# A change to a kernel

A Trainium2 kernel in raw Bass. Each change is traced through the code before it is run; then its result is given, and at the end why.

## The inputs

From the reference program:

~~~python
kernel_name = 'mk_xattn_ffn_d2_seqx_r8_640e4c'
~~~

The reference program's inputs, by name, type and shape:

~~~text
x: float32 [2, 256, 512]
ctx_4096: float32 [2, 512, 512]
mask_1x1xSxS2_ff0: float32 [1, 1, 256, 512]
L0_xattn_x1_scale: float32 [1]
L0_xattn_x1_zp: float32 [1]
L0_xattn_x2_scale: float32 [1]
L0_xattn_x2_zp: float32 [1]
L0_ffn_w_gate: float32 [1376, 512]
L0_ffn_w_up: float32 [1376, 512]
L0_ffn_w_down: float32 [512, 1376]
L1_xattn_q_proj_w: float32 [4096, 512]
L1_xattn_k_proj_w: float32 [1024, 512]
L1_xattn_v_proj_w: float32 [1024, 512]
L1_xattn_o_proj_w: float32 [512, 4096]
L1_xattn_q_norm_w: float32 [128]
L1_xattn_k_norm_w: float32 [128]
L1_ffn_router_w: float32 [512, 16]
L1_ffn_router_b: float32 [16]
L1_ffn_router_bias: float32 [16]
L1_ffn_ew1: float32 [16, 512, 128]
L1_ffn_eb1: float32 [16, 128]
L1_ffn_ew2: float32 [16, 512, 128]
L1_ffn_eb2: float32 [16, 128]
L1_ffn_ew3: float32 [16, 128, 512]
L1_ffn_eb3: float32 [16, 512]
L1_ffn_sw1: float32 [512, 256]
L1_ffn_sb1: float32 [256]
L1_ffn_sw2: float32 [512, 256]
L1_ffn_sb2: float32 [256]
L1_ffn_sw3: float32 [256, 512]
L1_ffn_sb3: float32 [512]
~~~

## The kernel

This version passes the check below. Parts that the changes do not touch are left out, as marked.

~~~python
import concourse.bass as bass
from concourse import mybir
from contextlib import ExitStack
F32 = mybir.dt.float32
F16 = mybir.dt.float16
BF16 = mybir.dt.bfloat16
ALU = mybir.AluOpType
ACT = mybir.ActivationFunctionType
AX = mybir.AxisListType
P = 128
B, SQ, D = 2, 256, 512
SKV = 512
TOK, KV = B * SQ, B * SKV
NT = TOK // P
KD = D // P
MT = KV // P
F = 1376
FT = (F + P - 1) // P
QB = 32
NCH = 3 * FT
H, HK, DH = 32, 8, 128
R = H // HK
NE, NS, INTER = 16, 2, 128
EX = NE + NS
EPS = 1e-5
MAGIC = 12582912.0
QMAX = 65535.0
TINY = 1e-12
SX = 16.0
SW = 64.0
SXW = SX * SW
SINT = 2.0 ** -8
SP = 1024.0
RAW = 3
WS = FT
SC = 4
class Chain:
    def __init__(self, eng, sem):
        self.eng, self.sem, self.n, self.k = eng, sem, 0, 0
    def mark(self, ins):
        ins.then_inc(self.sem, 1)
        self.n, self.k = self.n + 1, self.k + 1
        return self.n
    def link(self, ins):
        self.eng.wait_ge(self.sem, self.mark(ins))
    def wait(self, value):
        self.eng.wait_ge(self.sem, value)
    def loop(self, lo, hi, per, body):
        base, k = self.n, self.k
        with self.eng.Fori(lo, hi) as i:
            self.n = base + (i - lo) * per
            body(i)
            assert self.k - k == per, (self.k - k, per)
        self.n = base + (hi - lo) * per
def plain_loop(eng, lo, hi, body):
    with eng.Fori(lo, hi) as i:
        body(i)
def held(eng, value):
    return value if isinstance(value, int) else eng.snap(value)
def wait_apart(eng, sem, value, there):
    if not isinstance(value, int):
        eng.compute_val(value)
        eng.wait_ge(*there)
    eng.wait_ge(sem, value)
def block_kernel(nc, x, ctx, ctx_t, quant_par, ident_in, ffn_w, kv_w, mask, norm_w, wq, wo,
                 router_w, router_b, moe_w, moe_b, moe_b3, tri_in, out):
    es = ExitStack()
    with es:
        arena = es.enter_context(nc.sbuf_tensor("arena", [P, 202 * 256], F32))
        def carve(kib, shape, dtype=F32):
# ... lines 71 to 76 left out
            if dtype != F32:
                v = v.bitcast(dtype)
            if len(shape) == 2:
                v = v.rearrange("p (a b) -> p a b", a=shape[0])
            if len(shape) == 3:
                v = v.rearrange("p (a b c) -> p a b c", a=shape[0], b=shape[1])
            return v
        xres = carve(0, (NT, D))
        xn = carve(8, (NT, D))
        xt = [carve(16, (KD, TOK), F16), carve(20, (KD, TOK), F16)]
        ct = [carve(24, (KD, KV), F16), carve(32, (KD, KV), F16)]
        kt = [carve(40, (HK, KV), F16), carve(56, (HK, KV), F16)]
        vv = [carve(72, (MT, HK * DH), F16), carve(88, (MT, HK * DH), F16)]
        ctx_t_raw = carve(88, (KD, KV))
        ctx_raw = carve(150, (MT, D))
        q2 = carve(166, (MT, D), BF16)
        q1 = carve(174, (NT, D), BF16)
        q1t = carve(178, (KD, TOK), BF16)
        wf = [carve(104, (WS, D), F16), carve(115, (WS, D), F16)]
        kw_raw = carve(126, (KD, D))
        kw = [carve(134, (2, KD * D), F16), carve(142, (2, KD * D), F16)]
# ... lines 98 to 101 left out
        deq = carve(200, (1, D))
        sq0 = carve(182, (2, D))
        kn0 = carve(186, (1, D))
        vf = carve(24 - 16, (2, D))
        sig = carve(12, (2, TOK))
# ... lines 107 to 137 left out
        def small(name, shape, dtype=F32):
            return es.enter_context(nc.sbuf_tensor(name, [P] + list(shape), dtype))
# ... lines 140 to 159 left out
        rk = small("rk", [2, R])
# ... lines 161 to 167 left out
        def one(v, i):
            return v[:, bass.ds(i, 1)].squeeze(1) if not isinstance(i, int) else v[:, i]
        def cols(v, a, n):
            return v[:, bass.ds(a, n)]
        ps = es.enter_context(nc.psum_tensor("ps", [P, 8, 512], F32))
        def bank(i):
            return one(ps, i)
        def quarters(v):
            return v.rearrange("p (a b) -> p a b", a=4)
        names = set()
        def sem(name):
            assert name not in names
            names.add(name)
            return es.enter_context(nc.semaphore(name))
# ... lines 182 to 192 left out
        xn_ready, xt_ps, xt_hi, xt_lo = sem("xn_ready"), sem("xt_ps"), sem("xt_hi"), sem("xt_lo")
        ct_hi, ct_lo, kw_sc, kw_hi, kw_lo = sem("ct_hi"), sem("ct_lo"), sem("kw_sc"), sem("kw_hi"), sem("kw_lo")
        k_ps, k_sq, k_ms, k_rs, k_nm, k_t, k_hi, k_lo = (sem("k_ps"), sem("k_sq"), sem("k_ms"), sem("k_rs"),
                                                         sem("k_nm"), sem("k_t"), sem("k_hi"), sem("k_lo"))
        v_ps, v_cp, v_lo = sem("v_ps"), sem("v_cp"), sem("v_lo")
# ... lines 198 to 218 left out
        def split_count(e, k):
            if isinstance(e, int) and e == 0:
                return k + 1
            if k == 2:
                return 3 * e + (5 if not (isinstance(e, int) and e == EX - 1) else 3)
            return 3 * e + k + (1 if isinstance(e, int) and e == 1 else 0)
        @block.sync
        def _(sp):
# ... lines 227 to 231 left out
            def sp_wait(s, value):
                wait_apart(sp, s, value, (in_x, 16))
            def ring(n):
                if not isinstance(n, int) or n >= 1:
                    sp_wait(in_raw, n * 16)
                if not isinstance(n, int) or n >= RAW:
                    sp_wait(w_deq, n - RAW + 1)
                sp.dma_start(one(raw, n % RAW), one(ffn_w, n)).then_inc(in_raw, 16)
            def kw_load(c):
                if c >= 1:
                    sp.wait_ge(kw_lo, c)
                sp.dma_start(kw_raw, kv_w[c]).then_inc(in_kw, 16)
            kw_load(0)
# ... lines 245 to 250 left out
            plain_loop(sp, NCH - FT, NCH, ring)
            sp.wait_ge(v_ps, 2 * MT)
            sp.dma_start(aq_raw[:, 0], wq[0]).then_inc(in_aq, 16)
            sp.dma_start(ao_raw[:, 0], wo[0]).then_inc(in_ao, 16)
# ... lines 255 to 257 left out
            def attention_weights(g):
                sp_wait(aw_lo, g * 8 - 4)
                sp.dma_start(aq_raw[:, 0], wq[bass.ds(g, 1)].squeeze(0)).then_inc(in_aq, 16)
                sp_wait(aw_lo, g * 8)
                sp.dma_start(ao_raw[:, 0], wo[bass.ds(g, 1)].squeeze(0)).then_inc(in_ao, 16)
# ... lines 263 to 272 left out
            def expert_weights(e):
                sp_wait(in_me, e * 16)
                sp_wait(m_lo, split_count(e - 2, 2))
                sp.dma_start(one(me_raw, e % 2), moe_w[bass.ds(e, 1)].squeeze(0)).then_inc(in_me, 16)
# ... lines 277 to 283 left out
        def _(g):
# ... lines 285 to 288 left out
            def rstd(k):
                g.wait_ge(var_ready, k + 1)
                g.tensor_tensor(rs[:, :], ve[:, :], nh[:, 0:NT], ALU.pow).then_inc(rstd_ready, 1)
            rstd(0)
            def kw_split(c):
                g.wait_ge(in_kw, 16 * (c + 1))
                v = kw_raw.rearrange("p a b -> p (a b)")
                if c >= 2:
                    g.wait_ge(k_ps, (c - 1) * MT)
                g.tensor_scalar(v, v, SW, 1.0, ALU.mult, ALU.mult).then_inc(kw_sc, 1)
                g.wait_ge(kw_hi, c + 1)
                g.tensor_tensor(kw[1][:, c % 2], v, kw[0][:, c % 2], ALU.subtract).then_inc(kw_lo, 1)
            kw_split(0)
            rstd(1)
            kw_split(1)
            def k_pow(u):
                g.wait_ge(k_ms, u + 1)
                if not isinstance(u, int) or u >= 2:
                    g.wait_ge(k_nm, u - 1)
                g.tensor_tensor(one(rk, u % 2), one(ss, u % 2), nh[:, 0:R], ALU.pow).then_inc(k_rs, 1)
            k_pow(0)
            k_pow(1)
            plain_loop(g, 2, 2 * MT, k_pow)
            def divide(n):
                g.wait_ge(w_inv, n + 1)
                v = one(raw, n % RAW).rearrange("p (a b) -> p a b", b=QB)
                s = one(dsi, n % SC).unsqueeze(2).broadcast_to([P, D // QB, QB])
                g.tensor_tensor(v, v, s, ALU.mult).then_inc(w_div, 1)
            def scale_back(n):
                g.wait_ge(w_rnd, n + 1)
                v = one(raw, n % RAW).rearrange("p (a b) -> p a b", b=QB)
                s = one(dsc, n % SC).unsqueeze(2).broadcast_to([P, D // QB, QB])
                if not isinstance(n, int) or n >= 1:
                    g.wait_ge(w_t, n)
                g.tensor_tensor(deq[:, 0].rearrange("p (a b) -> p a b", b=QB), v, s, ALU.mult).then_inc(w_deq, 1)
            def weights(lo, hi, extra=None):
                def turn(n):
                    divide(n + 1)
                    scale_back(n)
                    if extra and not (isinstance(n, int) and n == lo):
                        extra(n - lo - 1)
                divide(lo)
                turn(lo)
                plain_loop(g, lo + 1, hi - 1, turn)
                scale_back(hi - 1)
                if extra:
                    extra(hi - 2 - lo)
                    extra(hi - 1 - lo)
            weights(0, FT)
            weights(FT, 2 * FT)
            kw_split(2)
            def v_low(u):
                g.wait_ge(v_cp, u + 1)
                c, m = u // MT, u % MT
                g.tensor_tensor(cols(one(vv[1], m), c * D, D), one(vf, u % 2), cols(one(vv[0], m), c * D, D),
                                ALU.subtract).then_inc(v_lo, 1)
            kw_split(3)
            weights(2 * FT, NCH, v_low)
            plain_loop(g, FT, 2 * MT, v_low)
            rstd(2)
            def attention_split(g_, part, k):
                src = (aq_raw, ao_raw)[part][:, 0, k * D:(k + 1) * D]
                lo, hi = (cols(one(w, g_ % 2), k * D, D) for w in ((aq, ao)[part][1], (aq, ao)[part][0]))
                if k == 0:
                    wait_apart(g, (in_aq, in_ao)[part], (g_ + 1) * 16, (const_g, 2))
                g.tensor_scalar(src, src, SW, 1.0, ALU.mult, ALU.mult).then_inc(aw_sc, 1)
                g.wait_ge(aw_hi, g_ * 8 + part * 4 + k + 1)
                g.tensor_tensor(lo, src, hi, ALU.subtract).then_inc(aw_lo, 1)
            for part in range(2):
                for k in range(4):
                    attention_split(0, part, k)
            def q_pow(u):
                g.wait_ge(a_ms, u + 1)
                g.tensor_tensor(rk[:, 0], ss[:, 0], nh[:, 0:R], ALU.pow).then_inc(a_rs, 1)
            def attention_step(j, s):
                u = 4 * j + s
                for h in range(R):
                    wait_apart(g, a_rd, 4 * u + h + 1, (const_g, 2))
                    g.tensor_scalar(pr[:, h], pr[:, h], rden[:, h:h + 1], SP, ALU.mult, ALU.mult)\
                     .then_inc(a_p, 1)
                if not isinstance(j, int) or u + 1 < HK * NT:
                    q_pow(u + 1)
                if not isinstance(j, int):
                    for i in range(2):
                        attention_split(j + 1, (s - 1) // 2, 2 * ((s - 1) % 2) + i)
            q_pow(0)
            attention_step(0, 0)
            with g.Fori(0, HK - 1) as j:
                for s in range(1, 5):
                    attention_step(j, s)
# ... lines 379 to 397 left out
            expert_split(1, 1, 1)
            def expert_turn(j):
                for s in range(2):
                    expert_split(2 * j + s, s, 0)
                    expert_split(2 * j + s, s, 1)
                    expert_split(2 * j + s - 1, 1 - s, 2)
            expert_turn(1)
            plain_loop(g, 2, EX // 2, expert_turn)
            expert_split(EX - 1, 1, 2)
        @block.scalar
        def _(a):
            def copy(out_, in_, scale=1.0, bias=0.0):
                return a.activation(out_, in_, ACT.Copy, scale=scale, bias=bias)
            a.wait_ge(in_ctt, 16)
            for k in range(KD):
                copy(ct[0][:, k], ctx_t_raw[:, k], SX).then_inc(ct_hi, 1)
            def kw_high(c):
                a.wait_ge(kw_sc, c + 1)
                copy(kw[0][:, c % 2], kw_raw.rearrange("p a b -> p (a b)")).then_inc(kw_hi, 1)
            kw_high(0)
            for k in range(KD):
                a.wait_ge(q1t_ps, k + 1)
                copy(q1t[:, k], bank(k).bitcast(BF16)[:, 0:TOK]).then_inc(q1t_ready, 1)
            kw_high(1)
            def hidden_high(n, scale):
                for k in range(KD):
                    a.wait_ge(xt_ps, KD * n + k + 1)
                    copy(xt[0][:, k], bank(k), scale).then_inc(xt_hi, 1)
            hidden_high(0, 1.0)
            def k_square(u):
                a.wait_ge(k_ps, u + 1)
                if not isinstance(u, int) or u >= 2:
                    a.wait_ge(k_ms, u - 1)
                a.activation(one(sq0, u % 2), bank(4 + u % 2), ACT.Square).then_inc(k_sq, 1)
            def k_high(u):
                a.wait_ge(k_t, u + 1)
                c, m = u // MT, u % MT
                copy(kt[0][:, bass.ds(4 * c, 4), bass.ds(m * P, P)], quarters(bank(6)), nws[:, 1:2]).then_inc(k_hi, 1)
            a.wait_ge(const_v, 3)
            k_square(0)
            k_square(1)
            def k_turn(u):
                k_square(u + 2)
                k_high(u)
            k_turn(0)
            plain_loop(a, 1, 2 * MT - 2, k_turn)
            k_high(2 * MT - 2)
            k_high(2 * MT - 1)
            def weight_high(n, reused=True):
                a.wait_ge(w_t, n + 1)
                if reused:
                    a.wait_ge(f_ps, n - WS + 1)
                copy(one(wf[0], n % WS), bank(2), SW).then_inc(w_hi, 1)
            def tile_out(n, dst, scale):
                a.wait_ge(f_ps, n + 1)
                copy(one(dst, n % FT), bank(n % 2), scale).then_inc(f_cp, 1)
            sx4 = aqp[:, 0, 4:5]
            def up_turn(n):
                weight_high(n + 1, reused=False)
                tile_out(n, up, sx4)
            weight_high(0, reused=False)
            plain_loop(a, 0, FT - 1, up_turn)
            tile_out(FT - 1, up, sx4)
            def quantise(src, j, i, done):
                copy(one(src, i), one(src, i), aqp[:, j, 0:1], MAGIC).then_inc(done, 1)
            weight_high(FT)
            a.wait_ge(par_ready, 2)
            def gate_turn(n):
                weight_high(n + 1)
                tile_out(n, gate, sx4)
                quantise(up, 1, n - FT, u_y)
            plain_loop(a, FT, 2 * FT - 1, gate_turn)
            tile_out(2 * FT - 1, gate, sx4)
            quantise(up, 1, FT - 1, u_y)
            kw_high(2)
            def v_out(u):
                c, m = u // MT, u % MT
                a.wait_ge(v_ps, u + 1)
                copy(cols(one(vv[0], m), c * D, D), bank(4 + u % 2), 1.0 / SW)
                if not isinstance(u, int) or u >= 2:
                    a.wait_ge(v_lo, u - 1)
                copy(one(vf, u % 2), bank(4 + u % 2), 1.0 / SW).then_inc(v_cp, 1)
            kw_high(3)
            def down_turn(n):
                weight_high(n)
                v_out(n - 2 * FT)
            down_turn(2 * FT)
            down_turn(2 * FT + 1)
            plain_loop(a, 2 * FT + 2, NCH, down_turn)
            plain_loop(a, FT, 2 * MT, v_out)
            def gate_front(i):
                quantise(gate, 2, i, g_y)
            def gate_sigmoid(i):
                wait_apart(a, g_dq, i + 1, (in_ctt, 16))
                a.activation(one(sig, i % 2), one(gate, i), ACT.Sigmoid).then_inc(own_a, 1)
                wait_apart(a, own_a, i + 1, (in_ctt, 16))
                copy(one(sig, i % 2), one(sig, i % 2), 65536.0, MAGIC).then_inc(s_y, 1)
# ... lines 495 to 500 left out
            def gate_step(i):
                gate_front(i)
                a.wait_ge(gs_done, i - 2)
                gate_sigmoid(i - 1)
            plain_loop(a, 3, FT, gate_step)
            a.wait_ge(gs_done, FT - 2)
            gate_sigmoid(FT - 1)
            a.wait_ge(par_ready, 4)
            plain_loop(a, 0, FT, lambda i: quantise(gate, 3, i, p_y))
            a.wait_ge(par_ready, 5)
            def out_quant(i):
                quantise(gate, 4, i, o_y)
            def out_high(i):
                a.wait_ge(o_int, i + 1)
                copy(one(og[0], i), one(gate, i)).then_inc(o_hi, 1)
            out_quant(0)
            def out_turn(i):
                out_quant(i + 1)
                out_high(i)
            plain_loop(a, 0, FT - 1, out_turn)
            out_high(FT - 1)
            def attention_high(g_, part, k):
                n = g_ * 8 + part * 4 + k
                a.wait_ge(aw_sc, n + 1)
                copy(cols(one((aq, ao)[part][0], g_ % 2), k * D, D),
                     (aq_raw, ao_raw)[part][:, 0, k * D:(k + 1) * D]).then_inc(aw_hi, 1)
            for part in range(2):
# ... lines 528 to 530 left out
            def q_square(u):
                a.wait_ge(a_q, u + 1)
                a.activation(sqa[:, 0], bank(4), ACT.Square).then_inc(a_sq, 1)
            def q_high(u):
                a.wait_ge(a_qt, u + 1)
                copy(qt[0], quarters(bank(5)), nws[:, 0:1]).then_inc(a_qh, 1)
            def o_high(u):
                a.wait_ge(a_o, u + 1)
                copy(ot[0], quarters(bank(6)), 1.0 / SP).then_inc(a_oh, 1)
            def attention_step(j, s):
                u = 4 * j + s
# ... lines 542 to 552 left out
                for h in range(R):
# ... lines 554 to 556 left out
                    if h == 0 and (not isinstance(j, int) or u >= 1):
                        a.wait_ge(a_o, u)
                    copy(pt[0][:, :, h * P:(h + 1) * P], quarters(bank(h))).then_inc(a_ph, 1)
                if not isinstance(j, int):
                    for i in range(2):
# ... lines 562 to 564 left out
            attention_step(0, 0)
            with a.Fori(0, HK - 1) as j:
                for s in range(1, 5):
                    attention_step(j, s)
# ... lines 569 to 571 left out
            def expert_high(e, q, k):
                a.wait_ge(m_sc, split_count(e, k))
                copy(me[0][:, q, k * D:(k + 1) * D], me_raw[:, q, k * D:(k + 1) * D]).then_inc(m_hi, 1)
# ... lines 575 to 599 left out
            expert_step(0, 1)
            with a.Fori(1, EX // 2 - 1) as j:
                for s in range(2):
                    expert_step(j, s)
# ... lines 604 to 606 left out
        def _(pe):
            def product(out_, lhs, rhs, first, last):
                pe.matmul(out_, lhs[0], rhs[0], start=first, stop=False)
                pe.matmul(out_, lhs[0], rhs[1], start=False, stop=False)
                return pe.matmul(out_, lhs[1], rhs[0], start=False, stop=last)
            pe.wait_ge(const_v, 1)
            pe.wait_ge(q1_ready, 1)
            for k in range(KD):
                for t in range(NT):
                    mm = pe.transpose(bank(k).bitcast(BF16)[:, t * P:(t + 1) * P], q1[:, t, k * P:(k + 1) * P],
                                      identb[:, :])
                mm.then_inc(q1t_ps, 1)
            pe.wait_ge(const_g, 2)
            pe.wait_ge(q2_ready, 1)
            for b in range(B):
                for k in range(KD):
                    mm = pe.matmul(bank(6 + b), ones[:, :], q2[:, b * KD + k], start=k == 0, stop=k == KD - 1)
                mm.then_inc(col_ps, 1)
            pe.wait_ge(q1t_ready, KD)
            for t in range(NT):
                for k in range(KD):
                    mm = pe.matmul(bank((4, 5, 0, 1)[t]), q1t[:, k, t * P:(t + 1) * P], q2[:, t // 2 * KD + k],
                                   start=k == 0, stop=k == KD - 1)
                mm.then_inc(x1_ps, 1)
            def spread(k):
                pe.wait_ge(ext_ready, k + 1)
                pe.transpose(bank(7)[0:2, 0:P], ext[:, :], ident[:, :]).then_inc(ext_t, 1)
                pe.wait_ge(row_ready, k + 1)
                pe.matmul(bank(7)[:, P:P + 2], onesf[0:2, :], row2[0:2, 2:4], start=True, stop=True).then_inc(ext_b, 1)
            spread(0)
            def hidden_transposes(n):
                pe.wait_ge(xn_ready, n + 1)
                for k in range(KD):
                    for t in range(NT):
                        mm = pe.transpose(bank(k)[:, t * P:(t + 1) * P], xn[:, t, k * P:(k + 1) * P], ident[:, :])
                    mm.then_inc(xt_ps, 1)
            hidden_transposes(0)
            def kv_product(u, dst):
                c, m = held(pe, u // MT % 2), held(pe, u % MT)
                for k in range(KD):
                    lhs = [cols(one(h, k), m * P, P) for h in ct]
                    rhs = [cols(one(h, c), k * D, D) for h in kw]
                    mm = product(dst, lhs, rhs, k == 0, k == KD - 1)
                return mm
            def k_unit(u):
                pe.wait_ge(kw_lo, u // MT + 1)
                if not isinstance(u, int) or u >= 2:
                    pe.wait_ge(k_nm, u - 1)
                kv_product(u, bank(4 + u % 2)).then_inc(k_ps, 1)
            def k_transposes(u):
                pe.wait_ge(k_nm, u + 1)
                if not isinstance(u, int) or u >= 1:
                    pe.wait_ge(k_lo, u)
                for h in range(4):
                    mm = pe.transpose(bank(6)[:, h * P:(h + 1) * P], kn0[:, 0, h * P:(h + 1) * P], ident[:, :])
                mm.then_inc(k_t, 1)
            pe.wait_ge(ct_lo, KD)
            k_unit(0)
            k_unit(1)
            def k_turn(u):
                k_unit(u + 2)
                k_transposes(u)
            k_turn(0)
            plain_loop(pe, 1, 2 * MT - 2, k_turn)
            k_transposes(2 * MT - 2)
            k_transposes(2 * MT - 1)
            def weight_transposes(n):
                pe.wait_ge(w_deq, n + 1)
                if not isinstance(n, int) or n >= 1:
                    pe.wait_ge(w_lo, n)
                for k in range(4):
                    mm = pe.transpose(bank(2)[:, k * P:(k + 1) * P], deq[:, 0, k * P:(k + 1) * P],
                                      ident[:, :])
                mm.then_inc(w_t, 1)
            def tile(n):
                pe.wait_ge(w_lo, n + 1)
                if not isinstance(n, int) or n >= 2:
                    pe.wait_ge(f_cp, n - 1)
                slot = held(pe, n % WS)
                for k in range(KD):
                    lhs = [one(h, slot)[:, k * P:(k + 1) * P] for h in wf]
                    mm = product(bank(n % 2), lhs, [h[:, k] for h in xt], k == 0, k == KD - 1)
                mm.then_inc(f_ps, 1)
            pe.wait_ge(xt_lo, KD)
            weight_transposes(0)
            def tile_turn(n):
                weight_transposes(n + 1)
                tile(n)
            tile_turn(0)
            tile_turn(1)
            plain_loop(pe, 2, FT - 1, tile_turn)
            tile(FT - 1)
            spread(1)
            weight_transposes(FT)
            plain_loop(pe, FT, 2 * FT - 1, tile_turn)
            tile(2 * FT - 1)
            spread(2)
            def v_unit(u):
                pe.wait_ge(kw_lo, u // MT + 3)
                if not isinstance(u, int) or u >= 2:
                    pe.wait_ge(v_cp, u - 1)
                kv_product(u, bank(4 + u % 2)).then_inc(v_ps, 1)
            weight_transposes(2 * FT)
            v_unit(0)
            weight_transposes(2 * FT + 1)
            v_unit(1)
            def v_turn(n):
                weight_transposes(n)
                v_unit(n - 2 * FT)
            plain_loop(pe, 2 * FT + 2, NCH, v_turn)
            plain_loop(pe, FT, 2 * MT, v_unit)
            spread(3)
            spread(4)
            def down(i, first=False, last=False):
                pe.wait_ge(o_lo, i + 1)
                for t in range(NT):
                    lhs = [cols(one(h, i), t * P, P) for h in og]
                    mm = product(bank(t), lhs, [one(h, i) for h in wf], first, last)
                    if last:
                        mm.then_inc(d_ps, 1)
            pe.wait_ge(w_lo, NCH)
            down(0, first=True)
            plain_loop(pe, 1, FT - 1, down)
            down(FT - 1, last=True)
            hidden_transposes(1)
            def q_unit(j, s):
                u, par_ = 4 * j + s, (j + s // 4) % 2
                if s % 4 == 0:
                    pe.wait_ge(aw_lo, (j + s // 4) * 8 + 4)
                if not isinstance(j, int) or u >= 1:
                    pe.wait_ge(a_qn, u)
                t = s % 4
                for k in range(KD):
                    rhs = [cols(one(h, par_), k * D, D) for h in aq]
                    mm = product(bank(4), [h[:, k, t * P:(t + 1) * P] for h in xt], rhs, k == 0, k == KD - 1)
                mm.then_inc(a_q, 1)
            def q_transposes(u):
                pe.wait_ge(a_qn, u + 1)
                if not isinstance(u, int) or u >= 1:
                    pe.wait_ge(a_ql, u)
                for h in range(R):
                    mm = pe.transpose(bank(5)[:, h * P:(h + 1) * P], qn[:, 0, h * P:(h + 1) * P], ident[:, :])
                mm.then_inc(a_qt, 1)
            def scores(j, s):
                u, grp, b = 4 * j + s, j + s // 4, s % 4 // 2
                pe.wait_ge(a_ql, u + 1)
                for h in range(R):
                    if not isinstance(j, int) or u >= 1:
                        pe.wait_ge(a_pl, 4 * u - 3 + h)
                    rhs = [cols(one(w, grp), b * SKV, SKV) for w in kt]
                    product(bank(h), [w[:, h] for w in qt], rhs, True, True).then_inc(a_s, 1)
            def values(j, s):
                u, grp, b = 4 * j + s, j + s // 4, s % 4 // 2
                pe.wait_ge(a_pl, 4 * u + 4)
                if not isinstance(j, int) or u >= 1:
                    pe.wait_ge(a_ol, u)
                for k in range(KD):
                    lhs = [cols(w[:, b * KD + k], grp * DH, DH) for w in vv]
                    mm = product(bank(6), lhs, [w[:, k] for w in pt], k == 0, k == KD - 1)
                mm.then_inc(a_o, 1)
            def p_transposes(u):
                for h in range(R):
                    pe.wait_ge(a_p, 4 * u + h + 1)
                    for k in range(KD):
                        mm = pe.transpose(bank(h)[:, k * P:(k + 1) * P], pr[:, h, k * P:(k + 1) * P], ident[:, :])
                    mm.then_inc(a_pt, 1)
            def project(j, s):
                u, par_ = 4 * j + s, (j + s // 4) % 2
                if s % 4 == 0:
                    pe.wait_ge(aw_lo, (j + s // 4) * 8 + 8)
                pe.wait_ge(a_ol, u + 1)
                if not isinstance(j, int) or u >= 1:
                    pe.wait_ge(a_x, u)
                for h in range(R):
                    rhs = [cols(one(w, par_), h * D, D) for w in ao]
                    mm = product(bank(7), [w[:, h] for w in ot], rhs, h == 0, h == R - 1)
                mm.then_inc(a_y, 1)
            def attention_step(j, s):
# ... lines 785 to 794 left out
                if not isinstance(j, int) or u >= 1:
                    project(j, s - 1)
            pe.wait_ge(xt_lo, 2 * KD)
            q_unit(0, 0)
            q_transposes(0)
            attention_step(0, 0)
            with pe.Fori(0, HK - 1) as j:
                for s in range(1, 5):
                    attention_step(j, s)
# ... lines 804 to 807 left out
            hidden_transposes(2)
            pe.wait_ge(xt_lo, 3 * KD)
            pe.wait_ge(r_ws, 2)
            for t in range(NT):
                for k in range(KD):
                    for i in range(2):
                        for w in range(2):
                            mm = pe.matmul(bank(4)[:, t * NE:(t + 1) * NE], xt[i][:, k, t * P:(t + 1) * P], rw[w][:, k],
                                           start=k + i + w == 0, stop=k == KD - 1 and i + w == 2)
            mm.then_inc(r_ps, 1)
            def hidden(e, q):
                pe.wait_ge(m_lo, split_count(e, 1))
                if not isinstance(e, int) or e >= 2:
                    pe.wait_ge(m_v, e - 1)
                for i in range(2):
                    for k in range(KD):
                        lhs = [w[:, q, i * D + k * P:i * D + (k + 1) * P] for w in me]
                        mm = product(bank(2 * q + i), lhs, [h[:, k] for h in xt], k == 0, k == KD - 1)
                    mm.then_inc(m_h, 1)
            def experts_out(e, q):
                pe.wait_ge(m_hl, e + 1)
                pe.wait_ge(m_lo, split_count(e, 2))
                for t in range(NT):
                    if not isinstance(e, int) or e >= 1:
                        pe.wait_ge(m_x, (e - 1) * NT + t + 1)
                    product(bank(4 + t), [h[:, q, t * P:(t + 1) * P] for h in ht],
                            [w[:, q, 2 * D:3 * D] for w in me], True, True).then_inc(m_y, 1)
            hidden(0, 0)
# ... lines 836 to 852 left out
        def _(v):
            own = Chain(v, own_v)
            def tt(out_, x_, y_, op):
                return v.tensor_tensor(out_, x_, y_, op)
            def ts(out_, x_, s1, o1, s2=None, o2=ALU.bypass):
                return v.tensor_scalar(out_, x_, s1, s2, o1, o2)
            def stt(out_, x_, s_, y_, o1, o2):
                return v.scalar_tensor_tensor(out_, x_, s_, y_, o1, o2)
            def flat(w):
                return w.rearrange("p a b -> p (a b)")
            v.memset(onesf[:, :], 1.0).then_inc(const_v, 1)
            v.wait_ge(in_par, 48)
            v.tensor_copy(identb[:, :], ident[:, :]).then_inc(const_v, 1)
            own.mark(ts(nws[:, 0:1], nw[:, 0:1], SW / DH ** 0.5, ALU.mult))
            ts(nws[:, 1:2], nw[:, 1:2], SX, ALU.mult).then_inc(const_v, 1)
            inv1, inv2, w1, w2, s12, c1, c2, k1 = (pc[:, i:i + 1] for i in range(8))
            own.mark(v.reciprocal(pc[:, 0:2], par[:, 0:2]))
            own.mark(ts(pc[:, 2:4], par[:, 2:4], -1.0, ALU.mult, 128.0, ALU.add))
            own.link(tt(s12, par[:, 0:1], par[:, 1:2], ALU.mult))
            own.mark(tt(c1, s12, w1, ALU.mult))
            own.mark(tt(c2, s12, w2, ALU.mult))
            own.link(ts(k1, w1, float(D), ALU.mult))
            def norm_stats(k, t):
                own.link(v.bn_stats(st6[:, t], xres[:, t]))
                own.link(v.bn_aggr(mv[:, t], st6[:, t]))
            def norm_var():
                ts(ve[:, :], mv[:, :, 1], EPS, ALU.add).then_inc(var_ready, 1)
# ... lines 880 to 906 left out
            for k in range(KD):
                v.wait_ge(ct_hi, k + 1)
                stt(ct[1][:, k], ctx_t_raw[:, k], SX, ct[0][:, k], ALU.mult, ALU.subtract).then_inc(ct_lo, 1)
            for t in range(NT):
                v.wait_ge(x1_ps, t + 1)
# ... lines 912 to 915 left out
            def normalise(k):
                v.wait_ge(rstd_ready, k + 1)
                for t in range(NT):
                    i = ts(xn[:, t], xres[:, t], mv[:, t, 0:1], ALU.subtract, rs[:, t:t + 1], ALU.mult)
                    if k != 1 and t == NT - 1:
                        i.then_inc(xn_ready, 1)
                    else:
                        own.mark(i)
            normalise(1)
            own.wait(own.n)
            def extrema(src, col):
                own.mark(v.tensor_reduce(mm2[:, 0, bass.ds(col, 1)], src, AX.X, ALU.max))
                own.mark(v.tensor_reduce(mm2[:, 1, bass.ds(col, 1)], src, AX.X, ALU.min, negate=True))
# ... lines 929 to 931 left out
            def parameters(k, n, factor):
# ... lines 933 to 936 left out
                v.wait_ge(ext_b, k + 1)
                yinv, lo, hi, s, s4, inv, z = (aqp[:, k, i:i + 1] for i in range(7))
                own.link(ts(ext[:, :], bank(7)[:, P:P + 2], 0.0, ALU.max, factor, ALU.mult))
                own.link(tt(s, ext[:, 0:1], ext[:, 1:2], ALU.add))
                own.link(ts(s, s, 1.0 / QMAX, ALU.mult, TINY, ALU.max))
                own.link(v.reciprocal(inv, s))
                own.mark(ts(s4, s, 4.0, ALU.mult))
                own.mark(ts(yinv, inv, factor, ALU.mult))
                own.link(ts(z, ext[:, 1:2], inv, ALU.mult, MAGIC, ALU.add))
                own.link(ts(z, z, MAGIC + QMAX, ALU.min, MAGIC, ALU.subtract))
                own.link(ts(lo, z, -1.0, ALU.mult, MAGIC, ALU.add))
                ts(hi, lo, QMAX, ALU.add).then_inc(par_ready, 1)
                v.wait_ge(par_ready, k + 1)
            def clip(dst, k):
                return ts(dst, dst, aqp[:, k, 1:2], ALU.max, aqp[:, k, 2:3], ALU.min)
            parameters(0, NT, 1.0)
            own.link(ts(flat(xn), flat(xn), aqp[:, 0, 0:1], ALU.mult, MAGIC, ALU.add))
            own.link(clip(flat(xn), 0))
            ts(flat(xn), flat(xn), MAGIC, ALU.subtract, SINT, ALU.mult).then_inc(xn_ready, 1)
            def hidden_low(n, scale):
                for k in range(KD):
                    v.wait_ge(xt_hi, KD * n + k + 1)
                    stt(xt[1][:, k], bank(k), scale, xt[0][:, k], ALU.mult, ALU.subtract).then_inc(xt_lo, 1)
            hidden_low(0, 1.0)
            def k_mean(u):
                v.wait_ge(k_sq, u + 1)
                ms = one(ss, u % 2)
                own.link(v.tensor_reduce(ms, quarters(one(sq0, u % 2)), AX.X, ALU.add))
                ts(ms, ms, 1.0 / DH, ALU.mult, EPS * SXW * SXW, ALU.add).then_inc(k_ms, 1)
            def k_norm(u):
                v.wait_ge(k_rs, u + 1)
                if not isinstance(u, int) or u >= 1:
                    v.wait_ge(k_t, u)
                tt(quarters(kn0[:, 0]), quarters(bank(4 + u % 2)), one(rk, u % 2).unsqueeze(2).broadcast_to([P, R, DH]),
                   ALU.mult).then_inc(k_nm, 1)
            def k_low(u):
                c, m = u // MT, u % MT
                v.wait_ge(k_hi, u + 1)
                dst = [w[:, bass.ds(4 * c, 4), bass.ds(m * P, P)] for w in kt]
                stt(dst[1], quarters(bank(6)), nws[:, 1:2], dst[0], ALU.mult, ALU.subtract).then_inc(k_lo, 1)
            def k_turn(u):
                k_mean(u + 2)
                k_norm(u + 1)
                k_low(u)
            k_mean(0)
            k_mean(1)
            k_norm(0)
            k_turn(0)
            own.loop(1, 2 * MT - 2, 1, k_turn)
            k_norm(2 * MT - 1)
            k_low(2 * MT - 2)
            k_low(2 * MT - 1)
            def block_scales(n):
                v.wait_ge(in_raw, 16 * (n + 1))
                s, i = one(dsc, n % SC), one(dsi, n % SC)
                src = one(raw, n % RAW).rearrange("p (a b) -> p a b", b=QB)
                own.link(v.tensor_reduce(s, src, AX.X, ALU.max, apply_absolute_value=True))
                own.link(ts(s, s, 1.0 / 7.0, ALU.mult, TINY, ALU.max))
                v.reciprocal(i, s).then_inc(w_inv, 1)
            def round_weights(n):
                v.wait_ge(w_div, n + 1)
                w = one(raw, n % RAW)
                own.link(ts(w, w, 7.0, ALU.min, -8.0, ALU.max))
                ts(w, w, MAGIC, ALU.add, MAGIC, ALU.subtract).then_inc(w_rnd, 1)
            def weight_low(n):
                v.wait_ge(w_hi, n + 1)
                stt(one(wf[1], n % WS), bank(2), SW, one(wf[0], n % WS), ALU.mult, ALU.subtract).then_inc(w_lo, 1)
            def weights(lo, hi, after=None, per=0):
                block_scales(lo)
                block_scales(lo + 1)
                round_weights(lo)
                block_scales(lo + 2)
                round_weights(lo + 1)
                weight_low(lo)
                def turn(n):
                    block_scales(n + 2)
                    if after:
                        after(n - 1)
                    round_weights(n + 1)
                    weight_low(n)
                own.loop(lo + 1, hi - 2, 3 + per, turn)
                if after:
                    after(hi - 3)
                round_weights(hi - 1)
                weight_low(hi - 2)
                if after:
                    after(hi - 2)
                weight_low(hi - 1)
                if after:
                    after(hi - 1)
            def tile_extrema(src):
                def after(n):
                    v.wait_ge(f_cp, n + 1)
                    extrema(one(src, n % FT), n % FT)
                return after
            weights(0, FT, after=tile_extrema(up), per=2)
            own.wait(own.n)
            parameters(1, FT, 1.0)
            def dequantise(dst, k, i, ready, done):
                v.wait_ge(ready, i + 1)
                own.link(clip(one(dst, i), k))
                ts(one(dst, i), one(dst, i), MAGIC, ALU.subtract, aqp[:, k, 3:4], ALU.mult).then_inc(done, 1)
            def gate_after(n):
                tile_extrema(gate)(n)
                dequantise(up, 1, n - FT, u_y, u_dq)
            weights(FT, 2 * FT, after=gate_after, per=3)
            own.wait(own.n)
            parameters(2, FT, 1.0)
            weights(2 * FT, NCH)
            def gate_front(i):
                dequantise(gate, 2, i, g_y, g_dq)
            def gate_back(i):
                v.wait_ge(s_y, i + 1)
                sg_, gt_ = one(sig, i % 2), one(gate, i)
                own.link(ts(sg_, sg_, MAGIC, ALU.max, MAGIC + QMAX, ALU.min))
                own.link(stt(gt_, sg_, MAGIC, gt_, ALU.subtract, ALU.mult))
                extrema(gt_, i)
            def gate_turn(i):
                gate_front(i)
                v.wait_ge(s_y, i)
                sg_, gt_ = one(sig, (i - 1) % 2), one(gate, i - 1)
                own.link(ts(sg_, sg_, MAGIC, ALU.max, MAGIC + QMAX, ALU.min))
                stt(gt_, sg_, MAGIC, gt_, ALU.subtract, ALU.mult).then_inc(gs_done, 1)
                v.wait_ge(gs_done, i)
                extrema(gt_, i - 1)
# ... lines 1062 to 1071 left out
            def times_up(i):
                v.wait_ge(p_y, i + 1)
                own.link(clip(one(gate, i), 3))
                own.link(stt(one(gate, i), one(gate, i), MAGIC, one(up, i), ALU.subtract, ALU.mult))
                extrema(one(gate, i), i)
# ... lines 1077 to 1079 left out
            def out_int(i):
                v.wait_ge(o_y, i + 1)
                own.link(clip(one(gate, i), 4))
                ts(one(gate, i), one(gate, i), MAGIC, ALU.subtract, SINT, ALU.mult).then_inc(o_int, 1)
            def out_low(i):
                v.wait_ge(o_hi, i + 1)
                tt(one(og[1], i), one(gate, i), one(og[0], i), ALU.subtract).then_inc(o_lo, 1)
            out_int(0)
            def out_turn(i):
                out_int(i + 1)
                out_low(i)
# ... lines 1091 to 1102 left out
            def q_mean(u):
                v.wait_ge(a_sq, u + 1)
                own.link(v.tensor_reduce(ss[:, 0], quarters(sqa[:, 0]), AX.X, ALU.add))
                ts(ss[:, 0], ss[:, 0], 1.0 / DH, ALU.mult, EPS * SXW * SXW, ALU.add).then_inc(a_ms, 1)
            def q_norm(u):
                v.wait_ge(a_rs, u + 1)
                if not isinstance(u, int) or u >= 1:
                    v.wait_ge(a_qt, u)
                tt(quarters(qn[:, 0]), quarters(bank(4)), rk[:, 0].unsqueeze(2).broadcast_to([P, R, DH]),
                   ALU.mult).then_inc(a_qn, 1)
            def q_low(u):
                v.wait_ge(a_qh, u + 1)
                stt(qt[1], quarters(bank(5)), nws[:, 0:1], qt[0], ALU.mult, ALU.subtract).then_inc(a_ql, 1)
            def o_low(u):
                v.wait_ge(a_oh, u + 1)
                stt(ot[1], quarters(bank(6)), 1.0 / SP, ot[0], ALU.mult, ALU.subtract).then_inc(a_ol, 1)
            def add_out(j, s):
                t = s % 4
                v.wait_ge(a_y, 4 * j + s + 1)
                stt(xres[:, t], bank(7), 1.0 / SXW, xres[:, t], ALU.mult, ALU.add).then_inc(a_x, 1)
            def attention_step(j, s):
# ... lines 1124 to 1142 left out
                for h in range(R):
                    if more and h == R - 1:
                        q_low(u + 1)
                    v.wait_ge(a_ph, 4 * u + h + 1)
                    tt(pt[1][:, :, h * P:(h + 1) * P], quarters(bank(h)), pt[0][:, :, h * P:(h + 1) * P],
                       ALU.subtract).then_inc(a_pl, 1)
                if not isinstance(j, int) or u >= 1:
# ... lines 1150 to 1154 left out
            def four_steps(j):
                for s in range(1, 5):
                    attention_step(j, s)
# ... lines 1158 to 1174 left out
            v.wait_ge(r_ws, 1)
            tt(flat(rw[1]), flat(rw_raw), flat(rw[0]), ALU.subtract).then_inc(r_ws, 1)
            normalise(3)
            hidden_low(2, SX)
            def over(w, n):
                return w.unsqueeze(2).broadcast_to([P, NT, n])
# ... lines 1181 to 1183 left out
            own.link(v.tensor_reduce(lmax, lg, AX.X, ALU.max))
            tt(lg, lg, over(lmax, NE), ALU.subtract).then_inc(r_sub, 1)
            v.wait_ge(r_exp, 1)
            own.link(v.tensor_reduce(lsum, lg, AX.X, ALU.add))
            own.link(v.reciprocal(linv, lsum))
            own.link(tt(score, lg, over(linv, NE), ALU.mult))
            own.link(tt(score, score, rbias, ALU.add))
            def ranks(dst, src, n):
                ra, rb_ = (w[:, :, 0:n * n].rearrange("p t (a b) -> p t a b", a=n) for w in (rt_a, rt_b))
                mine = src.unsqueeze(3).broadcast_to([P, NT, n, n])
                other = src.unsqueeze(2).broadcast_to([P, NT, n, n])
                low = tri[:, 0:n, 0:n].unsqueeze(1).broadcast_to([P, NT, n, n])
                own.mark(tt(ra, other, mine, ALU.is_gt))
                own.link(tt(rb_, other, mine, ALU.is_equal))
                own.link(tt(rb_, rb_, low, ALU.mult))
                own.link(tt(ra, ra, rb_, ALU.add))
                own.link(v.tensor_reduce(dst, ra, AX.X, ALU.add))
# ... lines 1201 to 1204 left out
            def groups(w):
                return flat(w).rearrange("p (a b) -> p a b", b=4)
            def spread4(w):
                return flat(w).unsqueeze(2).broadcast_to([P, NT * 4, 4])
# ... lines 1209 to 1218 left out
            def expert_step(j, s):
                e, q = 2 * j + s, s % 2
                v.wait_ge(m_sg, e + 1)
                stt(hu[:, q], bank(2 * q), mbs[:, 0, bass.ds(e, 1)], sg[:, q], ALU.add, ALU.mult).then_inc(m_u, 1)
                v.wait_ge(m_u, e + 1)
                v.wait_ge(m_h, 2 * e + 2)
                stt(hv[:, q], bank(2 * q + 1), mbs[:, 1, bass.ds(e, 1)], hu[:, q], ALU.add, ALU.mult).then_inc(m_v, 1)
                v.wait_ge(m_hh, e + 1)
                stt(ht[1][:, q], hv[:, q], 2.0 ** -16, ht[0][:, q], ALU.mult, ALU.subtract).then_inc(m_hl, 1)
            def expert_add(j, s):
                e = 2 * j + s
                for t in range(NT):
                    v.wait_ge(m_y, e * NT + t + 1)
                    stt(xres[:, t], bank(4 + t), gsc[:, t, bass.ds(e, 1)], xres[:, t], ALU.mult, ALU.add)\
                        .then_inc(m_x, 1)
# ... lines 1234 to 1242 left out
def kernel(**inputs):
# ... lines 1244 to 1247 left out
    def rows(a, n):
        return a.reshape(n, P, -1).transpose(1, 0, 2)
    def every(a):
        return np.broadcast_to(a, (P,) + a.shape)
# ... lines 1252 to 1272 left out
    def first(shared, experts):
        return np.concatenate([shared.reshape(D, NS, INTER).transpose(1, 0, 2), experts])
# ... lines 1275 to 1287 left out
    for name, a in given.items():
        a = np.ascontiguousarray(a)
        arrays[f"in_{name}"] = a
        args[name] = nc.dram_tensor(f"in_{name}", a.shape, mybir.dt.from_np(a.dtype), kind="ExternalInput").ap()
    out = nc.dram_tensor("out_x", (P, NT, D), F32, kind="ExternalOutput").ap()
# ... lines 1293 to 1296 left out
~~~

## The check

Each version is built for the chip and then run in the instruction-level simulator with its race detector on. The run must end, and the outputs must be finite and agree with the reference within bounds. A version can fail by a data race, a semaphore race, a deadlock, NaN or inf, wrong values, a read of memory that it has not written, or a refusal by the build. The simulator fills memory that was never written with NaN and refuses most reads of bytes that still belong to an earlier tile.

## Change 1, to the kernel above

~~~diff
--- before.py
+++ after.py
@@ -32,6 +32,9 @@
 SINT = 2.0 ** -8
 SP = 1024.0
 RAW = 3
+K_AHEAD = 3
+KB = 4
+KW = 4
 WS = FT
 SC = 4
 class Chain:
@@ -428,7 +431,7 @@
                 a.wait_ge(k_ps, u + 1)
                 if not isinstance(u, int) or u >= 2:
                     a.wait_ge(k_ms, u - 1)
-                a.activation(one(sq0, u % 2), bank(4 + u % 2), ACT.Square).then_inc(k_sq, 1)
+                a.activation(one(sq0, u % 2), bank(u % KB), ACT.Square).then_inc(k_sq, 1)
             def k_high(u):
                 a.wait_ge(k_t, u + 1)
                 c, m = u // MT, u % MT
@@ -641,18 +644,21 @@
                         mm = pe.transpose(bank(k)[:, t * P:(t + 1) * P], xn[:, t, k * P:(k + 1) * P], ident[:, :])
                     mm.then_inc(xt_ps, 1)
             hidden_transposes(0)
-            def kv_product(u, dst):
-                c, m = held(pe, u // MT % 2), held(pe, u % MT)
+            def kv_product(c, m, dst):
                 for k in range(KD):
-                    lhs = [cols(one(h, k), m * P, P) for h in ct]
+                    lhs = [cols(h[:, k], m * P, P) for h in ct]
                     rhs = [cols(one(h, c), k * D, D) for h in kw]
                     mm = product(dst, lhs, rhs, k == 0, k == KD - 1)
                 return mm
-            def k_unit(u):
-                pe.wait_ge(kw_lo, u // MT + 1)
-                if not isinstance(u, int) or u >= 2:
-                    pe.wait_ge(k_nm, u - 1)
-                kv_product(u, bank(4 + u % 2)).then_inc(k_ps, 1)
+            def k_unit(c, m):
+                u = c * MT + m
+                if m == 0:
+                    pe.wait_ge(kw_lo, c + 1)
+                if not isinstance(c, int) or u >= KB:
+                    pe.wait_ge(k_nm, u - KB + 1)
+                elif c == 0:
+                    pe.wait_ge(xt_lo, m + 1)
+                kv_product(c, m, bank(m % KB)).then_inc(k_ps, 1)
             def k_transposes(u):
                 pe.wait_ge(k_nm, u + 1)
                 if not isinstance(u, int) or u >= 1:
@@ -660,16 +666,13 @@
                 for h in range(4):
                     mm = pe.transpose(bank(6)[:, h * P:(h + 1) * P], kn0[:, 0, h * P:(h + 1) * P], ident[:, :])
                 mm.then_inc(k_t, 1)
-            pe.wait_ge(ct_lo, KD)
-            k_unit(0)
-            k_unit(1)
-            def k_turn(u):
-                k_unit(u + 2)
+            units = [(c, m) for c in range(KW // 2) for m in range(MT)]
+            for u, (c, m) in enumerate(units):
+                k_unit(c, m)
+                if u >= K_AHEAD:
+                    k_transposes(u - K_AHEAD)
+            for u in range(len(units) - K_AHEAD, len(units)):
                 k_transposes(u)
-            k_turn(0)
-            plain_loop(pe, 1, 2 * MT - 2, k_turn)
-            k_transposes(2 * MT - 2)
-            k_transposes(2 * MT - 1)
             def weight_transposes(n):
                 pe.wait_ge(w_deq, n + 1)
                 if not isinstance(n, int) or n >= 1:
@@ -678,43 +681,53 @@
                     mm = pe.transpose(bank(2)[:, k * P:(k + 1) * P], deq[:, 0, k * P:(k + 1) * P],
                                       ident[:, :])
                 mm.then_inc(w_t, 1)
-            def tile(n):
+            def tile(base, i, odd):
+                n = base + i
                 pe.wait_ge(w_lo, n + 1)
                 if not isinstance(n, int) or n >= 2:
                     pe.wait_ge(f_cp, n - 1)
-                slot = held(pe, n % WS)
                 for k in range(KD):
-                    lhs = [one(h, slot)[:, k * P:(k + 1) * P] for h in wf]
-                    mm = product(bank(n % 2), lhs, [h[:, k] for h in xt], k == 0, k == KD - 1)
+                    lhs = [cols(one(h, i), k * P, P) for h in wf]
+                    mm = product(bank(odd), lhs, [h[:, k] for h in xt], k == 0, k == KD - 1)
                 mm.then_inc(f_ps, 1)
             pe.wait_ge(xt_lo, KD)
             weight_transposes(0)
-            def tile_turn(n):
-                weight_transposes(n + 1)
-                tile(n)
-            tile_turn(0)
-            tile_turn(1)
-            plain_loop(pe, 2, FT - 1, tile_turn)
-            tile(FT - 1)
+            def tiles(base):
+                def step(i, odd):
+                    weight_transposes(base + i + 1)
+                    tile(base, i, odd)
+                for i in range(2):
+                    step(i, (base + i) % 2)
+                with pe.Fori(1, FT // 2) as j:
+                    for s in range(2):
+                        step(2 * j + s, (base + s) % 2)
+                tile(base, FT - 1, (base + FT - 1) % 2)
+            assert FT % 2 == 1
+            tiles(0)
             spread(1)
             weight_transposes(FT)
-            plain_loop(pe, FT, 2 * FT - 1, tile_turn)
-            tile(2 * FT - 1)
+            tiles(FT)
             spread(2)
-            def v_unit(u):
-                pe.wait_ge(kw_lo, u // MT + 3)
+            def v_unit(c, m, odd):
+                u = c * MT + m
+                pe.wait_ge(kw_lo, KW // 2 + c + 1)
                 if not isinstance(u, int) or u >= 2:
                     pe.wait_ge(v_cp, u - 1)
-                kv_product(u, bank(4 + u % 2)).then_inc(v_ps, 1)
-            weight_transposes(2 * FT)
-            v_unit(0)
-            weight_transposes(2 * FT + 1)
-            v_unit(1)
-            def v_turn(n):
-                weight_transposes(n)
-                v_unit(n - 2 * FT)
-            plain_loop(pe, 2 * FT + 2, NCH, v_turn)
-            plain_loop(pe, FT, 2 * MT, v_unit)
+                kv_product(c, m, bank(4 + odd)).then_inc(v_ps, 1)
+            def v_turn(c, m, odd):
+                weight_transposes(2 * FT + c * MT + m)
+                v_unit(c, m, odd)
+            def by_two(c, lo, hi, turn):
+                with pe.Fori(lo // 2, hi // 2) as j:
+                    for s in range(2):
+                        turn(c, 2 * j + s, s)
+            for m in range(2):
+                v_turn(0, m, m)
+            by_two(0, 2, MT, v_turn)
+            for m in range(FT - MT):
+                v_turn(1, m, m % 2)
+            v_unit(1, FT - MT, (FT - MT) % 2)
+            by_two(1, FT - MT + 1, MT, v_unit)
             spread(3)
             spread(4)
             def down(i, first=False, last=False):
@@ -967,7 +980,7 @@
                 v.wait_ge(k_rs, u + 1)
                 if not isinstance(u, int) or u >= 1:
                     v.wait_ge(k_t, u)
-                tt(quarters(kn0[:, 0]), quarters(bank(4 + u % 2)), one(rk, u % 2).unsqueeze(2).broadcast_to([P, R, DH]),
+                tt(quarters(kn0[:, 0]), quarters(bank(u % KB)), one(rk, u % 2).unsqueeze(2).broadcast_to([P, R, DH]),
                    ALU.mult).then_inc(k_nm, 1)
             def k_low(u):
                 c, m = u // MT, u % MT
@@ -1010,19 +1023,18 @@
                 weight_low(lo)
                 def turn(n):
                     block_scales(n + 2)
+                    round_weights(n + 1)
+                    weight_low(n)
                     if after:
                         after(n - 1)
-                    round_weights(n + 1)
-                    weight_low(n)
                 own.loop(lo + 1, hi - 2, 3 + per, turn)
-                if after:
-                    after(hi - 3)
                 round_weights(hi - 1)
                 weight_low(hi - 2)
                 if after:
-                    after(hi - 2)
+                    after(hi - 3)
                 weight_low(hi - 1)
                 if after:
+                    after(hi - 2)
                     after(hi - 1)
             def tile_extrema(src):
                 def after(n):
~~~

### Trace

1. The hunks in order.
 - Constants: `K_AHEAD = 3`, `KB = 4`, `KW = 4`.
 - ScalarE `k_square` reads `bank(u % KB)`, no longer 4/5.
 - PE `kv_product(c, m, dst)` uses direct indices, without `held`.
 - `k_unit(c, m)` writes `bank(m % KB)`. It waits `kw_lo` at m == 0, then `k_nm` at u-3, or `xt_lo` at m+1 for the first four units.
 - `pe.wait_ge(ct_lo, KD)` goes. The K loop is unrolled over 16 units, with transposes three behind.
 - `tile(base, i, odd)` and `tiles(base)` replace the tile loops.
 - `v_unit(c, m, odd)`, `v_turn` and `by_two` replace the V loops.
 - VectorE `k_norm` reads `bank(u % KB)`.
 - VectorE `weights` moves `after` behind `round_weights` and `weight_low`.

2. Banks at K start. `hidden_transposes(0)` wrote banks 0 to 3; ScalarE reads bank k and increments `xt_hi`, then VectorE reads it and increments `xt_lo`. Unit m (0..3) writes bank m after `pe.wait_ge(xt_lo, m + 1)`. VectorE's k-th read waited for `xt_hi` k+1, so both readers of bank m are done. While unit 0 writes bank 0, VectorE may read bank 1, which is a different bank and so no collision by the Trainium skill's PSUM page.

3. Does the removed `ct_lo` wait leave `ct[1]` unordered? VectorE writes `ct[1]` with `.then_inc(ct_lo, 1)`, then runs x1 handling, `normalise(1)`, `own.wait(own.n)`, `parameters(0, ...)`, and only then `hidden_low(0, 1.0)`, which gives `xt_lo`. So `xt_lo` >= 1 comes from an instruction behind all four `ct_lo` ones on one VectorE queue, with several waits on still later instructions in between. The question is whether a later VectorE completion covers earlier ones. The Trainium skill's TensorE page calls the VectorE queue strict FIFO, which by itself speaks of issue. The kernel's own handoff of `xn` in `normalise(3)` is of this form: only the t == NT-1 write increments `xn_ready`, while PE reads all four t. Here the gap is far longer, and completed `own.link` instructions lie in it. `ct[0]` is covered too, since VectorE waited `ct_hi` k+1 for each k. The order holds.

4. K reuse. Unit 4 (bank 0) waits `k_nm` 1; unit 5 `k_nm` 2; unit 15 (bank 3) `k_nm` 12, i.e. `k_norm(11)`, bank 3. `k_norm(u)` follows `k_rs`, `k_ms`, `k_sq` of u, so ScalarE's read of the bank is also over. Since MT = 8 is a multiple of 4, `m % KB` on PE equals `u % KB` on the readers: unit 9 has m = 1, bank 1, and 9 % 4 = 1.

5. Deadlock in K? PE runs units 0,1,2,3, transposes 0, unit 4, transposes 1, and so on. ScalarE: squares 0,1,2, then `k_high(0)` on `k_t` 1. VectorE: mean 0, mean 1, norm 0, mean 2 (`k_sq` 3), norm 1 (`k_t` 1), low 0. Transposes 0 needs `k_nm` 1, available after unit 0's chain and mean 1 (`k_sq` 2), whose unit 1 PE runs before transposes 0. Transposes 1 needs `k_nm` 2 and `k_lo` 1; norm 1 needs `k_rs` 2 and `k_t` 1, and low 0 needs `k_hi` 1 after `k_t` 1. Middle: unit 8 needs `kw_lo` 2, from `kw_split(1)`, which GpSimd runs before any `k_pow` and whose `kw_high(1)` ScalarE runs before `hidden_high`. Last: unit 15, transposes 12, then 13, 14, 15. No cycle.

6. Scratch slots. `sq0`, `ss`, `rk` keep `u % 2`, and their waits (`k_ms` u-1, `k_rs` u-1, `k_nm` u-1) do not depend on how far PE runs ahead. `kn0` is single: `k_norm(u)` waits `k_t` u. Bank 6: transposes(u) wait `k_lo` u. `kw_split(2)` overwrites slot 0 after `k_ps` 8, which are exactly the units with c == 0; `kw_split(3)` waits for 16.

7. Leaving K. `weight_transposes(0)` writes bank 2 and tiles write 0 and 1. Transposes 15 waited `k_nm` 16, so every read of banks 0..3 is finished. V starts on 4 and 5, where `k_square` and `k_norm` no longer read. Their older x1 contents fed `xres` before `xn_ready`; the exact lines 912 to 915 are left out, but that handoff to `xn` precedes this.

8. Index shapes. `h[:, k]` of a (KD, KV) view is [P, 1024]; `cols(..., m * P, P)` reaches 7*128+128 = 1024. `one(h, c)` has 2048 columns; `k * D` reaches 2048. `cols(one(h, i), k * P, P)` on `wf` stays within 512. Register expressions in matmul operands have the same form as in `down`, `scores` and `values`.

9. `tiles`, FT = 11. Base 0: i = 0, 1; `Fori(1, 5)` gives i = 2..9; then i = 10. Transposes issued: 1..10, with 0 before. Banks: i = 9 gives 1, i = 10 gives 0, matching `bank(n % 2)` in `tile_out`. Base 11: n = 11 has odd 1, j = 1, s = 0 gives n = 13 with odd 1, last n = 21 with odd 1. The `wf` slot n % 11 is i. Waits `w_lo` n+1 and `f_cp` n-1 use n = base + i, so all 22 tiles match.

10. V. m = 0, 1, then `Fori(1, 4)` gives m = 2..7: transposes 22..29. Then c = 1, m = 0..2: transposes 30..32, ending at NCH-1. `v_unit(1, 3, 1)` is u = 11; `Fori(2, 4)` gives m = 4..7, u = 12..15. Parity of m equals that of u, as 8 is even. `kw_lo` waits are 3 and 4, and slots 0 and 1 hold parts 2 and 3. `v_cp` u-1 guards each bank. `v_ps` ends at 16.

11. VectorE reorder. Could anything have relied on `after(n-1)` coming first? `weight_low(n)` needs `w_hi` n+1, from ScalarE's `weight_high(n)`, which follows only `tile_out(n-2)`; that needs tile n-2, hence `w_lo` n-1. PE issues transposes n before tile n-1, needing `w_deq` n+1, whose `w_rnd` n+1 comes from the preceding turn. `after(n-1)` waits `f_cp` n, needing `w_lo` n, already given. Tail: `weight_low(10)` precedes `after(9)`, `after(10)`, and its `w_hi` 11 precedes `tile_out(9)`. The gate phase adds `u_y` n-FT+1, given by ScalarE after `tile_out(n)` without a return wait. No deadlock.

12. `dsc`/`dsi`, four slots: `block_scales(n + 2)` overwrites n-2's slot. The previous turn's `weight_low(n-1)` implies `w_deq` n, so `scale_back(n-2)` is done. The `own.loop` count per turn stays 2+1+2 or 2+1+3, or 2+1 without `after`, and the `after` calls cover lo..hi-1 once each: loop n-1 = 0..7, tail 8, 9, 10. The later `own.wait(own.n)` covers the extrema.

13. Weighing. Every changed index, bank and wait maps onto its counterpart. The riskiest access is PE's first read of `ct[1]` without `ct_lo`; it closes through `pe.wait_ge(xt_lo, m + 1)`, whose increments sit behind the `ct_lo` instructions on VectorE. The forecast is that the version passes.

Verdict before the run: it passes the check (chance of passing: 91 in 100).

### Result

The version passed the check.

## Why change 1 passed

A near version failed with a data race:

~~~text
PsumBankConflict: PSUM bank conflict (core 0): Activation READ(ps) and the earlier PE WRITE(ps) both use PSUM bank 0, partitions 0-31, and nothing orders them: the earlier instruction is PE instruction #65 and engine Activation is only synchronized with PE instructions through #46.
Prior Instruction I-2002 :  PE Matmult out=[dt.float32@ps_set:[[4096, 128], [1, 512]]] in=[dt.float16@arena_set+69632:[[103424, 128], [1, 512]], dt.float16@arena_set+14336:[[103424, 128], [1, 128]]] start_tensor_calc=False stop_tensor_calc=False tile_size=(128, 128) tile_position=(0, 0) 
[cut]
~~~

From that version to this one:

~~~diff
--- before.py
+++ after.py
@@ -33,4 +33,5 @@
 SP = 1024.0
 RAW = 3
+K_AHEAD = 3
 KB = 4
 KW = 4
@@ -656,4 +657,6 @@
                 if not isinstance(c, int) or u >= KB:
                     pe.wait_ge(k_nm, u - KB + 1)
+                elif c == 0:
+                    pe.wait_ge(xt_lo, m + 1)
                 kv_product(c, m, bank(m % KB)).then_inc(k_ps, 1)
             def k_transposes(u):
@@ -664,14 +667,11 @@
                     mm = pe.transpose(bank(6)[:, h * P:(h + 1) * P], kn0[:, 0, h * P:(h + 1) * P], ident[:, :])
                 mm.then_inc(k_t, 1)
-            def k_chunk(c):
-                for m in range(3):
-                    k_unit(c, m)
-                for m in range(MT):
-                    if m + 3 < MT:
-                        k_unit(c, m + 3)
-                    k_transposes(c * MT + m)
-            pe.wait_ge(ct_lo, KD)
-            k_chunk(0)
-            plain_loop(pe, 1, KW // 2, k_chunk)
+            units = [(c, m) for c in range(KW // 2) for m in range(MT)]
+            for u, (c, m) in enumerate(units):
+                k_unit(c, m)
+                if u >= K_AHEAD:
+                    k_transposes(u - K_AHEAD)
+            for u in range(len(units) - K_AHEAD, len(units)):
+                k_transposes(u)
             def weight_transposes(n):
                 pe.wait_ge(w_deq, n + 1)
~~~

The easiest place to break is the first use of banks 0 to 3 by the K products. `hidden_transposes(0)` has just filled those banks. ScalarE (`copy(xt[0][:, k], bank(k), scale)`) and VectorE (`stt(xt[1][:, k], bank(k), ...)`) still have to read them. Here `elif c == 0: pe.wait_ge(xt_lo, m + 1)` holds unit m back. `xt_lo` m+1 follows VectorE's read of bank m, which itself waited for ScalarE's through `xt_hi`.

The near version lacked that branch. Its unit 0 waited only for `pe.wait_ge(ct_lo, KD)` and `kw_lo` 1, neither of which says anything about these reads. Its message fits exactly. The printed PE code issues 16 transposes, 8 column matmuls, 16 x1 matmuls, 2 in `spread(0)`, then 16 hidden transposes. `xt_ps` 1 is therefore #46, and unit 0's first k = 2 matmul is #65. The operand offsets also give k = 2, m = 0, c = 0. The Activation read is thus `hidden_high(0)` on bank 0.

The deciding rule comes from the message and the PSUM page: two engines must not touch one bank and quadrant unordered.

Later reuse is kept right by `pe.wait_ge(k_nm, u - KB + 1)`, with `m % KB` equal to `u % KB` because MT is 8. Dropping the `ct_lo` wait is covered because `xt_lo` comes from later VectorE instructions.

The trace in hindsight. The forecast was right. Step 2 decided it: it found that unit m waits for both readers of bank m through `xt_lo`, which is the line the near version lacked. Step 13 instead ranked the first read of `ct[1]` as riskiest; the near run shows the bank handoff was the place that broke. Step 7 leaned on left-out lines for the x1 handoff. Step 3 leaned on VectorE's queue order to let `xt_lo` stand for `ct_lo`; the result settles that the checker accepts this, while a chip run is not run. The pass also settles the deadlock questions of steps 5 and 11 in the simulator.

To carry over. When matmul output moves to PSUM banks that an earlier phase also used, check the first write to each bank for a wait on that phase's last reader, as well as the steady-state reuse wait.
